# A change to a kernel

A Trainium2 kernel in raw Bass. Each change is traced through the code before it is run; then its result is given, and at the end why.

## The inputs

From the reference program:

~~~python
kernel_name = 'mk_gnn_preln_d2_gnn_r64_388e84'
~~~

The reference program's inputs, by name, type and shape:

~~~text
x: float32 [50000, 256]
src: int32 [12500]
dst: int32 [12500]
edge_attr_64: float32 [12500, 64]
edge_weight: float32 [12500]
L0_gnn_ln_g: float32 [256]
L0_gnn_ln_b: float32 [256]
L0_gnn_Wq: float32 [256, 256]
L0_gnn_bq: float32 [256]
L0_gnn_Wk: float32 [256, 256]
L0_gnn_bk: float32 [256]
L0_gnn_Wv: float32 [256, 256]
L0_gnn_bv: float32 [256]
L0_gnn_Wo: float32 [256, 256]
L0_gnn_bo: float32 [256]
L0_gnn_Wdk: float32 [256, 64]
L0_gnn_bdk: float32 [256]
L0_gnn_Wdv: float32 [256, 64]
L0_gnn_bdv: float32 [256]
L1_gnn_W: float32 [256, 256]
L1_gnn_b: float32 [256]
L1_gnn_W1: float32 [256, 256]
L1_gnn_b1: float32 [256]
L1_gnn_W2: float32 [256, 256]
L1_gnn_b2: float32 [256]
~~~

## The kernel

This version passes the check below. Parts that the changes do not touch are left out, as marked.

~~~python
from contextlib import ExitStack
import concourse.bass as bass
import numpy as np
from concourse import mybir
P = 128
D = 256
R = 64
N = 50000
E = 12500
KC = D // P
EC = -(-E // P)
ET = E - (EC - 1) * P
G = 4
GN = G * P
NG = -(-N // GN)
GT = (N - (NG - 1) * GN) // G
COLS = NG * G
# ... lines 18 to 24 stand in the diff
Q = 4
# ... lines 26 to 34 stand in the diff
F32 = mybir.dt.float32
BF16 = mybir.dt.bfloat16
F16 = mybir.dt.float16
# ... lines 38 to 40 left out
class Step:
    def __init__(self, off, reg=None, unroll=1):
        self.off, self.reg, self.unroll = off, reg, unroll
    def back(self, n):
        return Step(self.off - n, self.reg, self.unroll)
    def within(self, count):
        return self.reg is not None or 0 <= self.off < count
    def past(self, n):
        return self.reg is not None or self.off >= n
    def value(self, add=0, times=1):
        if self.reg is None:
            return (self.off + add) * times
        return self.reg * (self.unroll * times) + (self.off + add) * times
    def slot(self, ring):
        return self.off % ring
    def pair(self):
        return self.off // 2 % 2
    def turns(self, ring, times=16, add=1):
        if self.reg is None:
            return times * (self.off // ring + add)
        return self.reg * (times * (self.unroll // ring)) + times * (self.off // ring + add)
def run_steps(eng, count, depth, unroll, warm, body, start=0, head=None):
    first = -(-(depth + warm) // unroll)
    last = (count - 1) // unroll
    for s in range(start, first * unroll):
        body(Step(s))
    if head is not None:
        eng.addr_align(256, offset=head, max_nops=0)
    with eng.Fori(first, last) as reg:
        for u in range(unroll):
            body(Step(u, reg, unroll))
    for s in range(last * unroll, count + depth):
        body(Step(s))
def build(nc, x, ends, dst, src, edge_attr, edge_weight, columns, qkv_t, qkv_b, wo_in, wd_in, w_in, w1_in, w2_in,
          bo, b2, out):
    ctx = ExitStack()
    with ctx:
        def sb(name, shape, dt=F32):
            return ctx.enter_context(nc.sbuf_tensor(name, shape, dt))
        def ring(name, n, shape, dt=F32):
            return [sb(f"{name}{i}", shape, dt) for i in range(n)]
        def sem(name):
            return ctx.enter_context(nc.semaphore(name))
        def sems(name, n):
            return [sem(f"{name}_{i}") for i in range(n)]
        sums0 = nc.dram_tensor("sums0_dram", (ROWS + P, D), F32).ap()
        sums1 = nc.dram_tensor("sums1_dram", (N + Q * SPARE, D), F32).ap()
        keys = nc.dram_tensor("keys_dram", (EC * P,), F32).ap()
        bank = ctx.enter_context(nc.psum_tensor("bank", [P, 8, 512], F32))
        identity = sb("identity", [P, P])
        earlier = sb("earlier", [P, Q * P])
        before, lower = earlier[:, (Q - 2) * P:], earlier[:, (Q - 1) * P:]
# ... lines 93 to 98 left out
        def place(taken, shape, dt=F32):
# ... lines 100 to 103 left out
            at0 = EC * D - taken[0] - words if taken is early else taken[0]
# ... lines 105 to 114 left out
        def temp(shape, dt=F32):
            return place(early, shape, dt)
        wq_t = temp([P, KC, 3 * D])
        qkv_w = sb("qkv_w", [P, KC, 3 * D])
# ... lines 119 to 132 left out
        ew_f = sb("ew_f", [P, EC])
        node_i = sb("node_i", [P, EC, 2], I32)
        e_key = temp([EC, P], I32)
        e_keyf = temp([EC, P])
        key_i = temp([P, EC, 2], I32)
        key_j = temp([P, EC, 2], I32)
        pkey = temp([P, EC])
        ckey = sb("ckey", [P, EC, 2])
        part_f = sb("part_f", [P, 1])
        valid = sb("valid", [P, EC])
        edge_no = temp([P, EC], I32)
        away = temp([P, EC])
        turns_i = temp([P, EC], I32)
        cut = sb("cut", [P, EC])
# ... lines 147 to 151 left out
        iota_c = sb("iota_c", [P, COLS], F16)
        iota_p = temp([P, P], F16)
        iota_i = temp([P, COLS], I32)
        deg1 = temp([P, COLS])
        root = temp([P, COLS])
        turn = temp([P, COLS])
# ... lines 158 to 165 stand in the diff
        s_fill, s_fill1, s_key, s_keys = sem("s_fill"), sem("s_fill1"), sem("s_key"), sem("s_keys")
        s_hot, s_hotmm, s_pass = sem("s_hot"), sem("s_hotmm"), sem("s_pass")
        s_fillrow, s_tab_sb, s_cos, s_zero = sem("s_fillrow"), sem("s_tab_sb"), sem("s_cos"), sem("s_zero")
        s_deg, s_rsq = sem("s_deg"), sem("s_rsq")
# ... lines 170 to 185 left out
        zT = ring("zT_", 2, [P, 2 * KC, P])
        DS = ring("ds_", 2, [P, 2 * D])
        KD = ring("kd_", 2, [P, D])
        junk = ring("junk_", 2, [P, D])
        junk_e = ring("junk_e_", 2, [P, 2 * P])
        at = ring("at_", 2, [P, 2])
        sa = ring("sa_", 2, [P, 2])
        aa = ring("aa_", 2, [P, 2])
        EQ = [ring(f"eq{i}_", 2, [P, (i + 1) * P]) for i in range(2)]
        MSG = ring("msg_", 2, [P, D])
        ST = ring("stt_", 2, [P, 2, KC, P])
        UB4 = sb("ub4", [P, 4, D])
        cnt = ring("cnt_", 2, [P, 2])
        fst = ring("fst_", 2, [P, 2])
        sidx = sb("sidx", [P, EC], I32)
        m_row, m_attr = sems("m_row", 2), sems("m_attr", 2)
        m_x = sems("m_x", 2)
        (m_st1, m_mv1, m_nm1, m_ve1, m_h, m_st2, m_mv2, m_ve, m_rs, m_nb, m_z, m_keep, m_T, m_zT, m_D, m_kv, m_q,
         m_ds, m_kd, m_at, m_sa, m_aa, m_eq, m_cnt, m_fst, m_idx, m_msg, m_S, m_ST, m_U, m_UB) = [
            sem("m_" + n) for n in ("st1 mv1 nm1 ve1 h st2 mv2 ve rs nb z keep T zT D kv q ds kd at sa aa eq cnt fst "
                                    "idx msg S ST U UB").split()]
        m_sc = sem("m_sc")
# ... lines 208 to 212 left out
        mv = ring("mv_", 2, [P, Q, 2])
        ve = ring("vec_", 2, [P, Q, 1])
        rs = ring("rsc_", 2, [P, Q, 1])
# ... lines 216 to 222 stand in the diff
        found = sb("found", [P, EC])
        picked = [CG[0].rearrange("p a d -> p (a d)")[:, i * COLS:(i + 1) * COLS] for i in range(4)]
# ... lines 225 to 230 stand in the diff
        n_row, n_key, n_c0, n_sc = sems("n_row", 2), sems("n_key", 2), sems("n_c0", 2), sem("n_sc")
        (n_x1, n_st, n_mv, n_ve, n_rs, n_nb, n_h, n_cnt, n_en, n_fst, n_idx, n_U, n_UB, n_ht, n_look,
         n_sel, n_norm, n_root, n_turn) = [
            sem("n_" + n) for n in "x1 st mv ve rs nb h cnt en fst idx U UB ht look sel norm root turn".split()]
        def part(width):
            return place(late, [P, width])
        X = [part(G * D) for _ in range(4)]
        X1 = [part(G * D) for _ in range(8)]
        H = [part(G * D) for _ in range(2)]
        H1 = [part(G * D) for _ in range(2)]
        AG = [part(G * D) for _ in range(2)]
        hT = [part(KC * GN) for _ in range(2)]
        rT = [part(KC * GN) for _ in range(2)]
        ROOMS = -(-late[0] // D)
        assert ROOMS <= Q * (NQ - 2)
# ... lines 246 to 250 left out
        b_ve, b_rs, b_nb = (ring(f"b_{n}_", 2, [P, 2 * G, 1]) for n in ("ve", "rs", "nb"))
# ... lines 252 to 256 left out
        def pass_on(eng, *waits):
            for s, v in waits:
                eng.wait_ge(s, v)
            if not all(isinstance(v, int) for _, v in waits):
                eng.sem_inc(s_pass)
        def group(t, k, parts=P):
            return t[bass.ds(k.value(0, GN), parts * G), :].rearrange("(p j) d -> p (j d)", j=G)
        def parts_of(k):
            return GT if k.reg is None and k.off == NG - 1 else P
        def chunks(k):
            return EC - Q * (NQ - 1) if k.reg is None and k.off == NQ - 1 else Q
        def quad(t, k, *i):
            return t[(slice(None), bass.ds(k.value(0, Q), chunks(k)), *i)]
        def last_quads(messages2, nodes):
            for i in range(AHEAD):
                if i == 0:
                    messages2(Step(NQ))
                if i == 2:
                    messages2(Step(NQ + 1))
                nodes(Step(i))
        def load_pair(eng, k):
            q = k.slot(2)
            if k.within(EP):
                if k.past(2):
                    pass_on(eng, (m_D, k.value(-1, 2)))
                eng.dma_start(aT[q][0:R, :], edge_attr[:, bass.ds(k.value(0, 2 * P), 2 * P)]).then_inc(m_attr[q], 16)
                if k.past(2):
                    pass_on(eng, (m_eq, k.value(-1)))
# ... lines 285 to 290 stand in the diff
            sp.dma_start(node_i[:, :, :], ends).then_inc(s_ends, 16)
            sp.dma_start(ew_f[:, :], edge_weight).then_inc(s_ew, 16)
            sp.dma_start(rows_b, bo.rearrange("(a d) -> a d", a=1).broadcast_to([P, G * D])).then_inc(s_fillrow, 16)
            sp.dma_start(e_dst[:, :], dst.rearrange("(c p) -> c p", p=P)).then_inc(s_rows, 16)
            LATER = 4
            def load_edges(s):
                if s.past(LOADED):
                    load_pair(sp, s)
                k = s.back(LATER)
                if k.within(EP):
                    for i in range(2):
                        sp.dma_start(sums1[bass.ds(k.value(0, 2 * GN) + i * GN, GN), :]
                                     .rearrange("(p j) d -> p (j d)", j=G), rows_0).then_inc(s_fill1, 16)
            assert NG == EC == 2 * EP
            for k in range(2):
                load_pair(sp, Step(k))
            sp.wait_ge(s_fillrow, 16)
            for i in range(NG):
                sp.dma_start(group(sums0, Step(i)), rows_b).then_inc(s_fill, 16)
            sp.dma_start(sums0[ROWS:ROWS + P, :], rows_b[:, 0:D]).then_inc(s_fill, 16)
            sp.wait_ge(s_key, 1)
            sp.dma_start(keys.rearrange("(c p) -> c p", p=P), e_keyf[:, :]).then_inc(s_keys, 16)
# ... lines 313 to 319 stand in the diff
                    wide = chunks(k) * P
                    if k.past(2):
                        pass_on(sp, (n_ht, k.value(-1)))
                    elif not k.past(1):
                        sp.wait_ge(s_keys, 16)
                    sp.dma_start(row_k[k.slot(2)][:, 0:wide],
                                 keys[bass.ds(k.value(0, Q * P), wide)].rearrange("(a e) -> a e", a=1)
                                 .broadcast_to([P, wide])).then_inc(n_key[k.slot(2)], 16)
                    if k.past(2):
                        pass_on(sp, (n_en, k.value(-1)))
                    sp.dma_start(row_s[k.slot(2)][:, 0:wide],
                                 src[bass.ds(k.value(0, Q * P), wide)].rearrange("(a e) -> a e", a=1)
                                 .broadcast_to([P, wide])).then_inc(n_row[k.slot(2)], 16)
            run_steps(sp, NQ, 0, 4, 4, load_src)
            sp.wait_ge(n_h, ROOMS // Q)
            STORE = NODE_STEPS + 1
            def nodes(s):
                k = s
                if k.within(NG):
                    if k.past(4):
                        pass_on(sp, (g_xh, k.value(-3)))
# ... lines 341 to 343 left out
                if k.within(NG):
                    if not k.past(1):
                        sp.wait_ge(n_sc, 16 * EC)
# ... lines 347 to 356 left out
            for q in range(2):
                sp.wait_ge(g_out[q], 16 * ((NG - q + 1) // 2))
        @block.gpsimd
        def _(pool):
            c = [0]
            def link(ins):
                c[0] += 1
                ins.then_inc(s_const, 1)
                pool.wait_ge(s_const, c[0])
# ... lines 366 to 378 left out
            last_row = pool.to_reg(ROWS + P - 1)
# ... lines 380 to 385 left out
            def scatter_add(sums, idx, rows, bound, done):
                pool.indirect_dma_start(sums, bass.IndirectOffsetOnAxis(idx, 0), rows, None,
                                        bounds_check=bound, compute_op=ALU.add).then_inc(done, 16)
            def gather(to, table, idx, bound, done):
                pool.indirect_dma_start(to, None, table, bass.IndirectOffsetOnAxis(idx, 0), bounds_check=bound,
# ... lines 391 to 394 left out
                for k in (2 * p, 2 * p + 1):
                    gather(XS[k % 4], x, node_i[:, k, 1:2], last_node, m_x[p % 2])
                    gather(kept[:, k, :], x, node_i[:, k, 0:1], last_node, m_x[p % 2])
# ... lines 398 to 403 stand in the diff
                    pool.wait_ge(m_idx, k + 1)
                    if k >= 1:
                        pool.wait_ge(m_sc, 32 * k)
# ... lines 407 to 414 stand in the diff
                        pool.wait_ge(m_z, 2 * k - 2)
                    pool.wait_ge(m_ve, k + 1)
                    pool.tensor_tensor(RS[k % 2][:, :, :, :].rearrange("p a b c -> p (a b) c"),
                                       VE[k % 2][:, 1:4, :, :].rearrange("p a b c -> p (a b) c"),
                                       minus_half[:, 0:6].rearrange("p (a b) -> p a b", b=1), ALU.pow).then_inc(m_rs, 1)
            def edges():
                link(pool.tensor_copy(dump_f[:, :], dump_i[:, :]))
                link(pool.tensor_scalar(part_f[:, :], dump_f[:, 0:1], float(-N), None, ALU.add))
# ... lines 423 to 432 left out
            for p in range(EP + SCATTER_LAG):
# ... lines 434 to 436 left out
            pool.wait_ge(m_sc, 16 * EC)
# ... lines 438 to 456 left out
            def nodes(s):
                k = s.back(2)
                if k.within(NG):
# ... lines 460 to 462 left out
                    pool.tensor_tensor(X1[k.slot(8)], X[k.slot(4)], H[k.slot(2)], ALU.add).then_inc(g_xh, 1)
                    pass_on(pool, (g_xh, k.value(1)))
                    pool.dma_start(X1[k.slot(8)][0:parts_of(k), :], group(sums0, k, parts_of(k)),
                                   accum_op=ALU.add).then_inc(g_s0[k.slot(4)], 16)
# ... lines 467 to 472 left out
            run_steps(pool, NG, NODE_STEPS, 8, 4, nodes, start=AHEAD)
        @block.vector
        def _(dve):
            c = [0]
            def link(ins):
                c[0] += 1
                ins.then_inc(s_dve, 1)
                dve.wait_ge(s_dve, c[0])
            link(dve.memset(half_pi[:, :], PI / 2))
            dve.wait_ge(s_const, 1)
            link(dve.tensor_copy(iota_c[:, :], iota_i[:, :]))
            link(dve.tensor_copy(iota_p[:, :], iota_i[:, 0:P]))
# ... lines 485 to 487 left out
            link(dve.tensor_copy(pkey[:, :], key_j[:, :, 1]))
            link(dve.tensor_scalar(key_i[:, :, :], node_i[:, :, :], 9, 2, ALU.logical_shift_right,
                                   ALU.logical_shift_left))
# ... lines 491 to 504 stand in the diff
                link(dve.tensor_scalar(cut[:, :], away[:, :], PI / CUTOFF, None, ALU.mult))
                link(dve.tensor_scalar(turns_i[:, :], cut[:, :], 0.5 / PI, None, ALU.mult))
                link(dve.tensor_copy(away[:, :], turns_i[:, :]))
                link(dve.scalar_tensor_tensor(cut[:, :], away[:, :], -2 * PI, cut[:, :], ALU.mult, ALU.add))
                link(dve.tensor_scalar(away[:, :], cut[:, :], -1.0, None, ALU.mult))
                link(dve.tensor_tensor(cut[:, :], cut[:, :], away[:, :], ALU.max))
                link(dve.tensor_scalar(away[:, :], cut[:, :], -1.0, 2 * PI, ALU.mult, ALU.add))
                link(dve.tensor_tensor(cut[:, :], cut[:, :], away[:, :], ALU.min))
                dve.tensor_scalar(cut[:, :], cut[:, :], 0.0, PI, ALU.max, ALU.min).then_inc(s_cos, 1)
            def cut_off():
                dve.wait_ge(s_cos, 2)
                link(dve.tensor_scalar(cut[:, :], cut[:, :], 0.5, 0.5, ALU.mult, ALU.add))
                link(dve.tensor_scalar(away[:, :], ew_f[:, :], CUTOFF, None, ALU.is_lt))
                link(dve.tensor_tensor(cut[:, :], cut[:, :], away[:, :], ALU.mult))
                link(dve.tensor_tensor(cut[:, :], cut[:, :], valid[:, :], ALU.mult))
            def subtract_first(i, c):
                w = (0, 512)[i]
                wide = min(512, 3 * D - w)
                dve.wait_ge(s_pre_pe, 1)
                link(dve.tensor_tensor(qkv_w[:, c, w:w + wide], qkv_w[:, c, w:w + wide], bank[:, i, 0:wide],
                                       ALU.subtract))
            def bias_row(i):
                w = (0, 512)[i]
                wide = min(512, 3 * D - w)
                link(dve.tensor_tensor(qkv_w[0:1, 0, w:w + wide], rows[:, w:w + wide], bank[0:1, 4 + i, 0:wide],
                                       ALU.add))
            def folded():
                dve.wait_ge(s_pre_pe, 2)
                link(dve.tensor_copy(w01[:, :, :].rearrange("p k d -> p (k d)"), bank[:, 3, :]))
# ... lines 534 to 540 stand in the diff
                dve.wait_ge(s_rsq, 1)
                link(dve.reciprocal(root[:, :], root[:, :]))
                link(dve.tensor_tensor(turn[:, :], root[:, :], root[:, :], ALU.mult))
                link(dve.tensor_tensor(turn[:, :], turn[:, :], deg1[:, :], ALU.mult))
                link(dve.tensor_scalar(turn[:, :], turn[:, :], -0.5, 1.5, ALU.mult, ALU.add))
# ... lines 546 to 563 stand in the diff
                    for i in range(2):
                        dve.bn_stats(st1[q][:, 0, i, :], XS[2 * q + i])
                    for i in range(2):
                        ins = dve.bn_stats(st1[q][:, 1, i, :], kept[:, bass.ds(a.value(0, 2) + i, 1), :]
                                           .rearrange("p a d -> p (a d)"))
                    ins.then_inc(m_st1, 1)
                def key(i):
                    q = m.slot(2)
                    dve.wait_ge(m_kv, m.value(0, 2) + i + 1)
                    dve.wait_ge(m_ds, m.value(0, 2) + i + 1)
                    dve.tensor_tensor(KD[i][:, :], bank[:, 2 + i, 0:D], DS[i][:, 0:D], ALU.mult).then_inc(m_kd, 1)
# ... lines 575 to 582 stand in the diff
                    q = z.slot(2)
                    dve.wait_ge(m_rs, z.value(1))
                    if z.past(2):
# ... lines 586 to 597 left out
                if a.within(EP):
# ... lines 599 to 605 left out
                    dve.tensor_scalar(VE[q][:, 0:2, :, 0], mv1[q][:, :, :, 1], EPS, None, ALU.add).then_inc(m_ve1, 1)
                if z.within(EP):
                    for i in range(2):
                        row = kept[:, bass.ds(z.value(0, 2) + i, 1), :].rearrange("p a d -> p (a d)")
                        ins = dve.scalar_tensor_tensor(row, G2[2 * z.slot(2) + i][:, 1, :],
                                                       RS[z.slot(2)][:, 0, i, :], row, ALU.mult, ALU.add)
                    ins.then_inc(m_keep, 1)
                if m.within(EP):
                    q = m.slot(2)
                    dve.wait_ge(m_row[q], m.turns(2))
                    if m.past(2):
                        dve.wait_ge(m_S, m.value(-1))
                    for i in range(2):
# ... lines 619 to 624 stand in the diff
                    for e in range(2):
# ... lines 626 to 631 stand in the diff
                    dve.tensor_tensor_reduce(junk_e[0][:, 0:P], EQ[0][q][:, :], lower, 1.0, 0.0, ALU.mult, ALU.add,
                                             cnt[q][:, 0:1])
                    dve.tensor_tensor_reduce(junk_e[1][:, :], EQ[1][q][:, :], before, 1.0, 0.0, ALU.mult, ALU.add,
# ... lines 635 to 643 left out
                if m.within(EP):
# ... lines 645 to 647 left out
                    dve.scalar_tensor_tensor(fst[q][:, :], cnt[q][:, :], 0.5, pair_of(off_d, m), ALU.is_lt,
                                             ALU.mult).then_inc(m_fst, 1)
                if g.within(EP):
# ... lines 651 to 653 left out
                    dve.scalar_tensor_tensor(VE[q][:, 2:4, :, 0], VE[q][:, 0:2, :, 0], EPS, mv2[q][:, :, :, 1],
                                             ALU.mult, ALU.add).then_inc(m_ve, 1)
                if m.within(EP):
# ... lines 657 to 695 stand in the diff
            for done, n in ((m_T, EC), (m_q, EC), (m_at, EC), (m_msg, EC)):
                dve.wait_ge(done, n)
            def messages2(s):
                k, a = s, s.back(1)
                q = a.slot(2)
                if a.within(NQ):
                    dve.wait_ge(n_look, a.value(1))
                    for i in range(chunks(a)):
                        ins = dve.scalar_tensor_tensor(
                            picked[i], iota_c[:, :], ckey[:, bass.ds(a.value(0, Q) + i, 1), 0],
                            bank[:, 2 + i, 0:COLS], ALU.is_equal, ALU.mult,
                            accum_out=found[:, bass.ds(a.value(0, Q) + i, 1)])
                    ins.then_inc(n_sel, 1)
                if k.within(NQ):
# ... lines 710 to 713 left out
                    dve.tensor_scalar(HT[k.slot(2)][:, 0:wide], row_k[k.slot(2)][:, 0:wide], part_f[:, 0:1], None,
                                      ALU.is_equal).then_inc(n_ht, 1)
                if a.within(NQ):
# ... lines 717 to 724 left out
                    if a.reg is None and a.off == NQ - 1:
                        dve.wait_ge(n_c0[q], 16 * Q * (a.off // 2) + 16 * n)
                    else:
                        dve.wait_ge(n_c0[q], a.turns(2, 16 * Q))
                    dve.tensor_tensor(quad(kept, a, slice(None)), quad(kept, a, slice(None)), C0[q][:, 0:n, :],
                                      ALU.add).then_inc(n_x1, 1)
                    dve.wait_ge(n_sel, a.value(1))
                    dve.tensor_tensor(quad(norm, a), quad(found, a), quad(ew_f, a), ALU.mult).then_inc(n_norm, 1)
# ... lines 733 to 750 left out
                    dve.tensor_scalar(ve[q][:, 0:n, :], mv[q][:, 0:n, 1:2], EPS, None, ALU.add).then_inc(n_ve, 1)
# ... lines 752 to 767 left out
                    dve.tensor_scalar(turn_q, turn_q, -0.5, 1.5, ALU.mult, ALU.add).then_inc(n_turn, 1)
# ... lines 769 to 776 left out
            def nodes(s):
                a, v, r, t = s, s.back(1), s.back(5), s.back(4)
                z = v.slot(2)
                if v.within(NG + 4):
                    dve.wait_ge(g_rs, v.value(1))
                    if r.within(NG):
                        dve.tensor_tensor(b_rs[z][:, G:2 * G, 0], b_rs[z][:, G:2 * G, 0],
                                          dinv2[:, bass.ds(r.value(0, G), G)], ALU.mult).then_inc(g_rsd, 1)
# ... lines 785 to 788 left out
                if k.within(NG):
                    dve.wait_ge(g_m2, k.value(1))
                    if k.past(2):
                        dve.wait_ge(g_out[k.slot(2)], k.back(2).turns(2))
                    to = 4 + 2 * k.slot(2)
                    dve.tensor_tensor(OUT[k.slot(2)], X1[k.slot(8)],
                                      bank[:, to:to + 2, :].rearrange("p a b -> p (a b)"), ALU.add).then_inc(g_fin, 1)
# ... lines 796 to 803 left out
                if a.within(NG + 4):
# ... lines 805 to 810 left out
                    dve.tensor_scalar(b_ve[a.slot(2)][:, :, :], b_mv[a.slot(2)][:, :, 1:2], EPS, None,
                                      ALU.add).then_inc(g_ve, 1)
                k = s.back(6)
                if k.within(NG):
# ... lines 815 to 818 left out
                    for j in range(G):
                        at0 = slice(j * D, (j + 1) * D)
                        ins = dve.scalar_tensor_tensor(AG[k.slot(2)][:, at0], S1[k.slot(4)][:, at0],
                                                       dinv[:, bass.ds(k.value(0, G) + j, 1)],
                                                       H1[k.slot(2)][:, at0], ALU.mult, ALU.add)
                    ins.then_inc(g_ag, 1)
            last_quads(messages2, nodes)
            run_steps(dve, NG, NODE_STEPS, 8, 4, nodes, start=AHEAD, head=0)
        @block.scalar
        def _(act):
# ... lines 829 to 836 left out
            for k in range(KC):
                ins = act.activation(qkv_w[:, k, :], wq_t[:, k, :], ACT.Copy, scale=g_col[:, k:k + 1])
            ins.then_inc(s_turned, 1)
            def messages(s):
                if s.reg is None and s.off == 3:
# ... lines 842 to 848 stand in the diff
                    k = s.back(4)
                    act.wait_ge(m_T, k.value(0, 2) + i + 1)
                    if k.past(1):
# ... lines 852 to 871 stand in the diff
                    if k.past(1):
                        act.wait_ge(m_msg, k.value(-1, 2) + i + 1)
                    act.activation(DS[i][:, :], bank[:, 1, :], ACT.Silu).then_inc(m_ds, 1)
                if s.back(4).within(EP):
                    silu_d(0)
                if s.reg is None and 2 <= s.off - 3 < LOADED:
                    load_pair(act, s.back(3))
                def scaled(i):
                    k = s.back(3)
# ... lines 881 to 884 left out
                    for e in range(2):
                        ins = act.activation(Z2[i][:, e, 1:D], G2[2 * q + i][:, e, 1:D], ACT.Identity,
                                             bias=nbz[q][:, e, i:i + 1], scale=RS[q][:, 1 + e, i, :])
# ... lines 888 to 893 stand in the diff
                if s.back(4).within(EP):
                    silu_d(1)
                k = s.back(1)
                if k.within(EP):
# ... lines 898 to 902 left out
                    for i in range(2):
                        act.activation(G2[2 * q + i][:, 0, :], XS[2 * q + i], ACT.Relu, bias=nm1[q][:, 0, i:i + 1])
                        ins = act.activation(G2[2 * q + i][:, 1, :], kept[:, bass.ds(k.value(0, 2) + i, 1), :]
                                             .rearrange("p a d -> p (a d)"), ACT.Relu, bias=nm1[q][:, 1, i:i + 1])
                    ins.then_inc(m_h, 1)
                k = s.back(5)
                if k.within(EP):
                    act.wait_ge(m_S, k.value(1))
                    if k.past(2):
# ... lines 912 to 918 stand in the diff
                if a.within(NQ):
                    act.wait_ge(n_ve, a.value(1))
                    if a.past(2):
# ... lines 922 to 926 left out
                    for i in range(n):
                        ins = act.activation(H1e[q][:, i, :], kept[:, bass.ds(a.value(0, Q) + i, 1), :]
# ... lines 929 to 934 left out
                    for i in range(n // 2):
                        ins = act.activation(UB2[q][i].rearrange("p i d -> p (i d)"), bank[:, 6 * q + i, :], ACT.Copy)
                    ins.then_inc(n_UB, 1)
            run_steps(act, NQ, 0, 4, 4, messages2)
            def nodes(s):
                k = s.back(7)
                if k.within(NG):
# ... lines 942 to 944 left out
                    act.activation(hT[k.slot(2)], bank[:, 0:KC, :].rearrange("p c n -> p (c n)"),
                                   ACT.Copy).then_inc(g_hT, 1)
# ... lines 947 to 965 left out
                k = s.back(8)
                if k.within(NG):
# ... lines 968 to 970 left out
                    for c in range(KC):
                        ins = act.activation(rT[k.slot(2)][:, c * GN:(c + 1) * GN], bank[:, 2 + c, :], ACT.Relu,
                                             bias=b01_col[:, c:c + 1])
                    ins.then_inc(g_rT, 1)
                if k.within(NG):
# ... lines 976 to 981 left out
                    act.activation(bank[:, to:to + 2, :].rearrange("p a b -> p (a b)"), b2_rows[:, :],
                                   ACT.Copy).then_inc(g_seed, 1)
            last_quads(messages2, nodes)
            run_steps(act, NG, NODE_STEPS, 8, 4, nodes, start=AHEAD)
# ... lines 986 to 1000 stand in the diff
            for i in range(3):
                for k in range(KC):
                    ins = pe.matmul(bank[0:3, 4 + i // 2, (i % 2) * D:(i % 2 + 1) * D],
                                    b_col[:, k:k + 1].broadcast_to([P, 3]), wq_t[:, k, i * D:(i + 1) * D],
                                    start=(k == 0), stop=(k == KC - 1))
            for i, w in enumerate((0, 512)):
                wide = min(512, 3 * D - w)
                ins = pe.matmul(bank[:, i, 0:wide], first_row[:, :], qkv_w[:, 0, w:w + wide], start=True, stop=True)
            ins.then_inc(s_pre_pe, 1)
            for m in range(KC):
                for k in range(KC):
                    pe.matmul(bank[:, 3, m * D:(m + 1) * D], w_t[:, k, m * P:(m + 1) * P], w1_raw[:, k, :],
                              start=(k == 0), stop=(k == KC - 1))
            for m in range(KC):
                for k in range(KC):
# ... lines 1016 to 1026 stand in the diff
                f = s.back(5)
                u = s.back(6)
                t = s.back(3)
                def turn(k, i):
                    pe.wait_ge(m_z, k.value(0, 2) + i + 1)
                    if i or k.past(1):
                        pe.wait_ge(m_zT, k.value(0, 2) + i)
                    for e in range(2):
                        for c in range(KC):
                            ins = pe.transpose(bank[:, 0, (e * KC + c) * P:(e * KC + c + 1) * P],
                                               Z2[i][:, e, c * P:(c + 1) * P], identity[:, :])
                    ins.then_inc(m_T, 1)
                def project(i):
# ... lines 1040 to 1046 left out
                    pe.matmul(bank[:, 1, :], aT[k.slot(2)][:, i * P:(i + 1) * P], wd_t[:, :], start=True,
                              stop=True).then_inc(m_D, 1)
                    pe.wait_ge(m_zT, k.value(0, 2) + i + 1)
                    if k.past(1):
                        pe.wait_ge(m_msg, k.value(-1, 2) + i + 1)
                    for c in range(KC):
# ... lines 1053 to 1062 stand in the diff
                    project(0)
                    turn(m, 1)
                if f.within(EP):
                    q = f.slot(2)
                    pe.wait_ge(m_msg, f.value(1, 2))
# ... lines 1068 to 1070 left out
                    for c in range(KC):
                        own, rest = MSG[0][:, c * P:(c + 1) * P], MSG[1][:, c * P:(c + 1) * P]
                        pe.matmul(bank[:, 5, c * P:(c + 1) * P], own, EQ[0][q][:, :], start=True, stop=False)
                        pe.matmul(bank[:, 5, c * P:(c + 1) * P], rest, EQ[1][q][:, 0:P], start=False, stop=True)
                        ins = pe.matmul(bank[:, 5, (KC + c) * P:(KC + c + 1) * P], rest, EQ[1][q][:, P:2 * P],
                                        start=True, stop=True)
# ... lines 1077 to 1096 stand in the diff
                    if not k.past(1):
                        for done, n in ((m_msg, EC), (m_at, EC), (m_ST, EP), (m_zT, EC), (m_ds, EC), (m_UB, EP)):
                            pe.wait_ge(done, n)
# ... lines 1100 to 1102 left out
                    for i in range(chunks(k)):
                        ins = pe.matmul(bank[:, 2 + i, 0:COLS], HT[k.slot(2)][:, i * P:(i + 1) * P], dinv[:, :],
                                        start=True, stop=True)
                    ins.then_inc(n_look, 1)
                if a.within(NQ):
# ... lines 1108 to 1112 left out
                    for to in range(n):
                        for i in range(to, n):
                            ins = pe.matmul(bank[:, 6 * q + to // 2, (to % 2) * D:(to % 2 + 1) * D],
                                            EN[q][i][:, to * P:(to + 1) * P], H1e[q][:, i, :], start=(i == to),
# ... lines 1117 to 1206 left out
~~~

## The check

Each version is built for the chip and then run in the instruction-level simulator with its race detector on. The run must end, and the outputs must be finite and agree with the reference within bounds. A version can fail by a data race, a semaphore race, a deadlock, NaN or inf, wrong values, a read of memory that it has not written, or a refusal by the build. The simulator fills memory that was never written with NaN and refuses most reads of bytes that still belong to an earlier tile. The race detector takes semaphore waits and drains, with what follows from them, as order. Queue order serves between TensorE's matmuls and transposes, except in the row-tile case below; on another engine it does not order a compute instruction's write after an earlier compute instruction's read, whatever the distance. It also counts as data races, when nothing orders them, two engines on one PSUM bank and 32-partition quadrant, reads included; two matmuls from different row tiles of one tiling mode into one bank and quadrant; and two Pool instructions in which different Q7 cores both read or both write the same 16 partitions, the cores being counted from each operand's start partition. A wait on an engine's compute instruction covers its earlier compute instructions. Most reads of SBUF or PSUM bytes last written under another tensor's name are refused, padding included.

## Change 1, to the kernel above

~~~diff
--- before.py
+++ after.py
@@ -18,7 +18,6 @@
 ROWS = NG * GN
 assert ROWS - N >= P
 MESSAGE_STEPS = 7
-SCATTER_LAG = 9
 QUAD_STEPS = 2
 NODE_STEPS = 11
 EP = EC // 2
@@ -26,9 +25,11 @@
 NQ = -(-EC // Q)
 SPARE = ROWS - N
 AHEAD = 5
-HOT_FIRST, HOT_LOOPS = 48, 80
-HOT_STEP = 6
-LOADED = 6
+HOT_STEPS = (10, 8, 8, 8, 11, 11, 11, 11, 10, 10)
+HOT_RING = 6
+SCATTER_LAG = 9
+POWER_FIRST = 11
+LOADED = 10
 CUTOFF = 5.0
 EPS = 1e-5
 PI = 3.14159265358979
@@ -158,8 +159,8 @@
         some = temp([P, COLS])
         dinv = sb("dinv", [P, COLS])
         dinv2 = sb("dinv2", [P, COLS])
-        hot_p = [temp([P, P]) for _ in range(4)]
-        hot_c = [temp([P, COLS]) for _ in range(4)]
+        hot_p = [temp([P, P]) for _ in range(HOT_RING)]
+        hot_c = [temp([P, COLS]) for _ in range(HOT_RING)]
         s_ldw, s_rows, s_ends, s_ew, s_qkv = sem("s_ldw"), sem("s_rows"), sem("s_ends"), sem("s_ew"), sem("s_qkv")
         s_edges = sem("s_edges")
         s_const, s_dve, s_pre_pe = sem("s_const"), sem("s_dve"), sem("s_pre_pe")
@@ -216,7 +217,6 @@
         nb = ring("nb_", 2, [P, Q, 1])
         roots, inv, sq = (ring(f"{n}_", 2, [P, Q, 1]) for n in ("roots", "inv", "sq"))
         EN = [[KD[q] if i == 1 else sb(f"en{i}_{q}", [P, (i + 1) * P]) for i in range(Q)] for q in range(2)]
-        UB = [UB4[:, 2 * i:2 * i + 2, :].rearrange("p a d -> p (a d)") for i in range(2)] + [e[3][:, :] for e in EN]
         sidx2 = ring("sidx2_", 4, [P, Q], I32)
         row_k = ring("row_k_", 2, [P, Q * P])
         HT = [z[:, :, :].rearrange("p a d -> p (a d)") for z in Z2]
@@ -225,6 +225,10 @@
         row_s = ring("row_s_", 2, [P, Q * P], I32)
         cnt2 = ring("cnt2_", 2, [P, Q])
         fst2 = ring("fst2_", 2, [P, Q])
+        early_ub = [UB4[:, 2 * i:2 * i + 2, :].rearrange("p a d -> p (a d)") for i in range(2)] + [
+            e[3][:, :] for e in EN] + [t[:, :] for t in row_k] + [t[:, :].bitcast(F32) for t in row_s]
+        def ub_slot(k):
+            return early_ub[k.off if k.reg is None and k.off < 8 else k.slot(4)]
         counted = [t[:, :] for t in DS] + [t[:, :, :].rearrange("p a e -> p (a e)") for t in zT]
         UB2 = [[UB4[:, 0:2, :], UB4[:, 2:4, :]],
                [t[:, :, :, :].rearrange("p i c e -> p (i c e)").rearrange("p (i d) -> p i d", d=D) for t in ST]]
@@ -285,6 +289,9 @@
                 eng.dma_start(row_d[q][:, :],
                               dst[bass.ds(k.value(0, 2 * P), 2 * P)].rearrange("(a e) -> a e", a=1)
                               .broadcast_to([P, 2 * P])).then_inc(m_row[q], 16)
+        def hots(step):
+            return range(sum(HOT_STEPS[:step]), sum(HOT_STEPS[:step + 1]))
+        assert sum(HOT_STEPS) == EC
         block = ctx.enter_context(nc.Block())
         @block.sync
         def _(sp):
@@ -313,7 +320,7 @@
             sp.wait_ge(s_zero, 1)
             for i in range(1, Q):
                 sp.dma_start(sums1[N + i * SPARE:N + i * SPARE + P, :], rows_0[:, 0:D]).then_inc(s_fill1, 16)
-            run_steps(sp, EP, LATER, 2, 2, load_edges, start=LATER)
+            run_steps(sp, EP, LATER, 2, LOADED - LATER, load_edges, start=LATER)
             def load_src(s):
                 k = s
                 if k.within(NQ):
@@ -398,6 +405,8 @@
             def messages(p):
                 if p < EP:
                     gather_x(p)
+                if p < POWER_FIRST:
+                    power(p - 2)
                 k = p - SCATTER_LAG
                 if 0 <= k < EP:
                     pool.wait_ge(m_UB, k + 1)
@@ -407,8 +416,11 @@
                     else:
                         pool.wait_ge(s_fill, 16 * (NG + 1))
                     for i in range(2):
-                        scatter_add(sums0, sidx[:, 2 * k + i:2 * k + i + 1], UB[k % 4][:, i * D:(i + 1) * D], last_row, m_sc)
-                k = p - 2
+                        scatter_add(sums0, sidx[:, 2 * k + i:2 * k + i + 1], ub_slot(Step(k))[:, i * D:(i + 1) * D],
+                                    last_row, m_sc)
+                if p >= POWER_FIRST:
+                    power(p - 2)
+            def power(k):
                 if 0 <= k < EP:
                     if k >= 2:
                         pool.wait_ge(m_keep, k - 1)
@@ -491,14 +503,12 @@
             link(dve.tensor_scalar(key_j[:, :, :], node_i[:, :, :], G - 1, None, ALU.bitwise_and))
             link(dve.tensor_tensor(ckey[:, :, :], key_i[:, :, :], key_j[:, :, :], ALU.add))
             dve.wait_ge(s_ew, 16)
-            def col(t, k, *i):
-                return t[(slice(None), bass.ds(k.value(0), 1), *i)]
             def hot(k):
-                q = k.slot(4)
-                if k.past(4):
-                    dve.wait_ge(s_hotmm, k.value(-3))
-                dve.tensor_scalar(hot_p[q][:, :], iota_p[:, :], col(pkey, k), col(ew_f, k), ALU.is_equal, ALU.mult)
-                dve.tensor_scalar(hot_c[q][:, :], iota_c[:, :], col(ckey, k, 1), None, ALU.is_equal).then_inc(s_hot, 1)
+                q = k % HOT_RING
+                if k >= HOT_RING:
+                    dve.wait_ge(s_hotmm, k - HOT_RING + 1)
+                dve.tensor_scalar(hot_p[q][:, :], iota_p[:, :], pkey[:, k:k + 1], ew_f[:, k:k + 1], ALU.is_equal, ALU.mult)
+                dve.tensor_scalar(hot_c[q][:, :], iota_c[:, :], ckey[:, k:k + 1, 1], None, ALU.is_equal).then_inc(s_hot, 1)
             def cosine():
                 link(dve.tensor_scalar(away[:, :], ew_f[:, :], -1.0, None, ALU.mult))
                 link(dve.tensor_tensor(away[:, :], away[:, :], ew_f[:, :], ALU.max))
@@ -534,7 +544,7 @@
                 dve.tensor_tensor(b01_col[:, :], b1_col, bank[:, 2, 0:KC], ALU.add).then_inc(s_ready, 1)
             def degrees():
                 dve.wait_ge(s_hotmm, EC)
-                link(dve.tensor_scalar(deg1[:, :], bank[:, 6, 0:COLS], 1.0, None, ALU.add))
+                link(dve.tensor_scalar(deg1[:, :], bank[:, 7, 0:COLS], 1.0, None, ALU.add))
                 link(dve.tensor_scalar(some[:, :], deg1[:, :], 0.0, None, ALU.is_gt))
                 dve.tensor_scalar(deg1[:, :], deg1[:, :], 1e-30, None, ALU.max).then_inc(s_deg, 1)
             def inverse_roots():
@@ -546,18 +556,16 @@
                 link(dve.tensor_tensor(root[:, :], root[:, :], turn[:, :], ALU.mult))
                 link(dve.tensor_tensor(dinv[:, :], root[:, :], some[:, :], ALU.mult))
                 dve.tensor_tensor(dinv2[:, :], dinv[:, :], dinv[:, :], ALU.mult).then_inc(s_tab_sb, 1)
-            for k in range(4):
-                hot(Step(k))
+            for k in hots(0):
+                hot(k)
             for i in range(2):
                 link(dve.memset(aT[i][R:R + 1, :], 1.0))
                 link(dve.memset(Z2[i][:, :, 0:1], 1.0))
-            with dve.Fori(1, HOT_LOOPS // 4) as reg:
-                for u in range(4):
-                    hot(Step(u, reg, 4))
             def pair_of(t, k, *i):
                 return t[(slice(None), bass.ds(k.value(0, 2), 2), *i)]
             def messages(s):
-                a, g, z, m = s.back(1), s.back(2), s.back(3), s.back(4)
+                a, g, z, m, f = s.back(1), s.back(2), s.back(3), s.back(4), s.back(5)
+                own = hots(s.off) if s.reg is None and s.off > 0 else ()
                 if a.within(EP):
                     q = a.slot(2)
                     dve.wait_ge(m_x[q], a.turns(2, 64))
@@ -575,8 +583,20 @@
                 def attend(i):
                     dve.wait_ge(m_q, m.value(0, 2) + i + 1)
                     dve.wait_ge(m_kd, m.value(0, 2) + i + 1)
-                    dve.tensor_tensor_reduce(junk[i][:, :], bank[:, 4 + 3 * i, 0:D], KD[i][:, :], 1.0, 0.0,
+                    dve.tensor_tensor_reduce(junk[i][:, :], bank[:, 4, i * D:(i + 1) * D], KD[i][:, :], 1.0, 0.0,
                                              ALU.mult, ALU.add, at[m.slot(2)][:, i:i + 1]).then_inc(m_at, 1)
+                def message(k, i):
+                    q = k.slot(2)
+                    dve.wait_ge(m_sa, k.value(0, 2) + i + 1)
+                    dve.tensor_tensor(aa[q][:, i:i + 1], sa[q][:, i:i + 1], cut[:, bass.ds(k.value(0, 2) + i, 1)],
+                                      ALU.mult).then_inc(m_aa, 1)
+                    dve.wait_ge(m_aa, k.value(0, 2) + i + 1)
+                    if k.past(1):
+                        dve.wait_ge(m_S, k.value(0))
+                    dve.scalar_tensor_tensor(MSG[i][:, :], bank[:, 2 + i, D:2 * D], aa[q][:, i:i + 1],
+                                             DS[i][:, D:2 * D], ALU.mult, ALU.mult).then_inc(m_msg, 1)
+                if f.within(EP):
+                    message(f, 1)
                 if m.within(EP):
                     key(0)
                 if z.within(EP):
@@ -619,6 +639,7 @@
                         ins = dve.tensor_scalar(EQ[i][q][:, :], row_d[q][:, 0:(i + 1) * P],
                                                 dst_f[:, bass.ds(m.value(0, 2) + i, 1)], None, ALU.is_equal)
                     ins.then_inc(m_eq, 1)
+                    message(m, 0)
                 if g.within(EP):
                     q = g.slot(2)
                     dve.wait_ge(m_h, g.value(1))
@@ -626,6 +647,8 @@
                         for i in range(2):
                             ins = dve.bn_stats(st2[q][:, e, i, :], G2[2 * q + i][:, e, :])
                     ins.then_inc(m_st2, 1)
+                for j in own[:HOT_RING]:
+                    hot(j)
                 if m.within(EP):
                     q = m.slot(2)
                     dve.wait_ge(m_eq, m.value(1))
@@ -657,39 +680,30 @@
                     q = m.slot(2)
                     dve.wait_ge(m_fst, m.value(1))
                     dve.tensor_tensor(pair_of(sidx, m), fst[q][:, :], dump_f[:, 0:2], ALU.add).then_inc(m_idx, 1)
-                    dve.wait_ge(m_sa, m.value(1))
-                    dve.tensor_tensor(aa[q][:, :], sa[q][:, :], pair_of(cut, m), ALU.mult).then_inc(m_aa, 1)
-                    dve.wait_ge(m_aa, m.value(1))
-                    if m.past(1):
-                        dve.wait_ge(m_S, m.value(0))
-                    for i in range(2):
-                        dve.scalar_tensor_tensor(MSG[i][:, :], bank[:, 2 + i, D:2 * D], aa[q][:, i:i + 1],
-                                                 DS[i][:, D:2 * D], ALU.mult, ALU.mult).then_inc(m_msg, 1)
-                if s.reg is None and 1 <= s.off <= 3:
-                    at0 = HOT_LOOPS + HOT_STEP * (s.off - 1)
-                    for k in range(at0, min(at0 + HOT_STEP, EC)):
-                        hot(Step(k))
-                        j = k - at0
-                        if s.off == 1 and j < 4:
-                            subtract_first(j // 2, j % 2)
-                        if s.off == 2 and j < 2:
-                            bias_row(j)
-                        if s.off == 2 and j == 3:
-                            folded()
+                if s.reg is None and s.off == 2:
+                    for j in range(4):
+                        subtract_first(j // 2, j % 2)
+                if s.reg is None and s.off == 3:
+                    for j in range(2):
+                        bias_row(j)
+                    folded()
+                for j in own[HOT_RING:]:
+                    hot(j)
                 if s.reg is None and s.off == 2:
                     cosine()
                 if s.reg is None and s.off == 3:
                     dve.memset(fill_0, 0.0).then_inc(s_zero, 1)
-                    degrees()
                     dve.wait_ge(s_edges, 1)
                     cut_off()
                     dve.wait_ge(s_rows, 16)
                     link(dve.tensor_scalar(e_key[:, :], e_dst[:, :], 2, P - 1, ALU.logical_shift_right,
                                            ALU.bitwise_and))
                     dve.tensor_copy(e_keyf[:, :], e_key[:, :]).then_inc(s_key, 1)
-                if s.reg is None and s.off == 5:
+                if s.reg is None and s.off == len(HOT_STEPS):
+                    degrees()
+                if s.reg is None and s.off == len(HOT_STEPS) + 2:
                     inverse_roots()
-            run_steps(dve, EP, MESSAGE_STEPS, 2, 2, messages)
+            run_steps(dve, EP, MESSAGE_STEPS, 2, 6, messages)
             dve.wait_ge(m_keep, EP)
             dve.wait_ge(s_fill, 16 * (NG + 1))
             dve.wait_ge(s_fill1, 16 * (NG + Q - 1))
@@ -842,7 +856,7 @@
                     act.wait_ge(s_cos, 1)
                     act.wait_ge(s_dve, 1)
                     act.activation(cut[:, :], cut[:, :], ACT.Sin, bias=half_pi[:, 0:1], scale=-1.0).then_inc(s_cos, 1)
-                if s.reg is None and s.off == 4:
+                if s.reg is None and s.off == len(HOT_STEPS) + 1:
                     act.wait_ge(s_deg, 1)
                     act.activation(root[:, :], deg1[:, :], ACT.Sqrt).then_inc(s_rsq, 1)
                 def turned(i):
@@ -852,20 +866,21 @@
                         act.wait_ge(m_q, k.value(-1, 2) + i + 1)
                     act.activation(zT[i][:, :, :].rearrange("p a e -> p (a e)"), bank[:, 0, :],
                                    ACT.Copy).then_inc(m_zT, 1)
+                def attended(k, i):
+                    act.wait_ge(m_at, k.value(0, 2) + i + 1)
+                    if k.past(2):
+                        act.wait_ge(m_aa, k.value(-2, 2) + i + 1)
+                    act.activation(sa[k.slot(2)][:, i:i + 1], at[k.slot(2)][:, i:i + 1], ACT.Silu).then_inc(m_sa, 1)
                 if s.back(4).within(EP):
                     turned(0)
-                k = s.back(5)
-                if k.within(EP):
-                    act.wait_ge(m_at, k.value(1, 2))
-                    if k.past(2):
-                        act.wait_ge(m_aa, k.value(-1))
-                    act.activation(sa[k.slot(2)][:, :], at[k.slot(2)][:, :], ACT.Silu).then_inc(m_sa, 1)
+                if s.back(5).within(EP):
+                    attended(s.back(5), 1)
                 k = s.back(7)
                 if k.within(EP):
                     act.wait_ge(m_U, k.value(1))
-                    if k.past(4):
+                    if k.past(8):
                         act.wait_ge(m_sc, k.value(-3, 32))
-                    act.activation(UB[k.slot(4)], bank[:, 6, :], ACT.Copy).then_inc(m_UB, 1)
+                    act.activation(ub_slot(k), bank[:, 6, :], ACT.Copy).then_inc(m_UB, 1)
                 def silu_d(i):
                     k = s.back(4)
                     act.wait_ge(m_D, k.value(0, 2) + i + 1)
@@ -888,6 +903,7 @@
                     ins.then_inc(m_z, 1)
                 if s.back(4).within(EP):
                     turned(1)
+                    attended(s.back(4), 0)
                 if s.back(3).within(EP):
                     scaled(0)
                     scaled(1)
@@ -912,7 +928,7 @@
                         act.wait_ge(m_U, k.value(-1))
                     act.activation(ST[k.slot(2)][:, :, :, :].rearrange("p a k e -> p (a k e)"), bank[:, 5, :],
                                    ACT.Copy).then_inc(m_ST, 1)
-            run_steps(act, EP, MESSAGE_STEPS, 4, 4, messages)
+            run_steps(act, EP, MESSAGE_STEPS, 4, 9, messages)
             def messages2(s):
                 a = s.back(1)
                 q, n = a.slot(2), chunks(a)
@@ -986,15 +1002,12 @@
         @block.tensor
         def _(pe):
             def hot(k):
-                q = k.slot(4)
-                pe.wait_ge(s_hot, k.value(1))
-                first, last = k.reg is None and k.off == 0, k.reg is None and k.off == EC - 1
-                pe.matmul(bank[:, 6, 0:COLS], hot_p[q][:, :], hot_c[q][:, :], start=first, stop=last).then_inc(s_hotmm, 1)
-            for k in range(4):
-                hot(Step(k))
-            with pe.Fori(1, HOT_FIRST // 4) as reg:
-                for u in range(4):
-                    hot(Step(u, reg, 4))
+                pe.wait_ge(s_hot, k + 1)
+                pe.matmul(bank[:, 7, 0:COLS], hot_p[k % HOT_RING][:, :], hot_c[k % HOT_RING][:, :], start=k == 0,
+                          stop=k == EC - 1).then_inc(s_hotmm, 1)
+            for step in range(2):
+                for k in hots(step):
+                    hot(k)
             pe.wait_ge(s_ldw, 96)
             pe.wait_ge(s_const, 10)
             pe.wait_ge(s_turned, 1)
@@ -1016,11 +1029,6 @@
                     ins = pe.matmul(bank[:, 2, m:m + 1], w1_raw[:, k, m * P:(m + 1) * P], b0_col[:, k:k + 1],
                                     start=(k == 0), stop=(k == KC - 1))
             ins.then_inc(s_pre_pe, 1)
-            with pe.Fori(HOT_FIRST // 4, HOT_LOOPS // 4) as reg:
-                for u in range(4):
-                    hot(Step(u, reg, 4))
-            for k in range(HOT_LOOPS, EC):
-                hot(Step(k))
             pe.wait_ge(s_const, 8)
             def messages(s):
                 m = s.back(4)
@@ -1053,10 +1061,10 @@
                         ins = pe.matmul(bank[:, 2 + i, :], zT[i][:, c, :], qkv_w[:, c, D:3 * D], start=(c == 0),
                                         stop=(c == KC - 1))
                     ins.then_inc(m_kv, 1)
-                    if k.past(1):
-                        pe.wait_ge(m_at, k.value(-1, 2) + i + 1)
+                    if i or k.past(1):
+                        pe.wait_ge(m_at, k.value(0, 2) + i)
                     for c in range(KC):
-                        ins = pe.matmul(bank[:, 4 + 3 * i, 0:D], zT[i][:, KC + c, :], qkv_w[:, c, 0:D],
+                        ins = pe.matmul(bank[:, 4, i * D:(i + 1) * D], zT[i][:, KC + c, :], qkv_w[:, c, 0:D],
                                         start=(c == 0), stop=(c == KC - 1))
                     ins.then_inc(m_q, 1)
                 if m.within(EP):
@@ -1077,20 +1085,21 @@
                     ins.then_inc(m_S, 1)
                 if m.within(EP):
                     project(1)
+                if s.reg is None and s.off >= 2:
+                    for k in hots(s.off):
+                        hot(k)
+                if t.within(EP):
+                    turn(t, 0)
                 if u.within(EP):
                     pe.wait_ge(m_ST, u.value(1))
                     if u.past(1):
                         pe.wait_ge(m_UB, u.value(0))
-                    else:
-                        pe.wait_ge(s_deg, 1)
                     for i in range(2):
                         for c in range(KC):
                             ins = pe.matmul(bank[:, 6, i * D:(i + 1) * D], ST[u.slot(2)][:, i, c, :], wo_t[:, c, :],
                                             start=(c == 0), stop=(c == KC - 1))
                     ins.then_inc(m_U, 1)
-                if t.within(EP):
-                    turn(t, 0)
-            run_steps(pe, EP, MESSAGE_STEPS, 2, 2, messages)
+            run_steps(pe, EP, MESSAGE_STEPS, 2, 6, messages)
             def messages2(s):
                 k, a = s, s.back(1)
                 if k.within(NQ):
~~~

### Trace

Step 1. The diff in order.
- Constants: HOT_STEPS, HOT_RING 6, POWER_FIRST 11, LOADED 10; SCATTER_LAG stays 9.
- `hot_p`, `hot_c` rings go from 4 to 6.
- UB becomes `early_ub` (8 slots, adding row_k and row_s) with `ub_slot`.
- `hots(step)` is added; the SP warm-up becomes LOADED - LATER = 6.
- Pool: `power` moves before or after the scatter.
- DVE: `hot` takes ints; the degree sum moves from bank 6 to bank 7; `message(k, i)` is split per chunk; `subtract_first`, `bias_row` and `folded` move to steps 2 and 3; `degrees` moves to step 10 and `inverse_roots` to 12.
- ACT: `attended(k, i)`, root at step 11, UB wait past 8, warm 9.
- PE: hots inside the steps, both q products in bank 4, `turn(t, 0)` before U, the s_deg wait removed.

Step 2. Counts. EC = 98, EP = 49, COLS = 392. 10+8+8+8+44+10+10 = 98, so the assert holds. DVE and PE: first = ceil(13/2) = 7, so steps 0..13 are static, 14..47 loop, 48..55 static. Steps 10 and 12 are reached once. ACT: first = ceil(16/4) = 4, so 0..15 are static and step 11 exists. In the tail, `hots(48)` is range(98, 98), empty. SP: first = 5, static 4..9, and loads start at 10. ACT loads 2..9 at steps 5..12. Every pair is loaded once.

Step 3. Hot ring. `dve.wait_ge(s_hotmm, k - HOT_RING + 1)`: the middle six of step 2 are 18..23 and wait up to 18; PE has done 0..17 before its preamble. Then 24, 25 wait 19, 20, from PE step 2. In step 4, 34..39 wait up to 34, all from PE step 3; 40..44 wait 35..39, from PE step 4, which by then has s_hot up to 40. Step 9 ends with 97. Each ring reuse waits for matmul k-6. No cycle appears: the first six need only the previous step's matmuls.

Step 4. Does the late fold race with PE? `bias_row` and `folded` now close DVE step 3, while `turn(t, 0)` in PE step 3 needs only m_z, which derives from earlier in DVE step 3. PE then reaches qkv_w and banks 2..4 in step 4. But PE step 3 first runs hots 26..33, and 32, 33 are `own[HOT_RING:]`, issued after `folded()`. `pe.wait_ge(s_hot, k + 1)` with 34 therefore covers the writes to qkv_w and the DVE reads of banks 0..5. For `subtract_first`, s_pre_pe 1 comes from the PE preamble, which needs hots 0..17 only, so step 2 does not block.

Step 5. Bank 7. The group starts at k = 0 and stops at 97. The printed preamble uses banks 0..5, and U uses 6. `degrees` waits s_hotmm 98 before reading bank 7. The messages no longer touch 7, and messages2 writes it much later. With the degree sum gone from bank 6, the s_deg wait before U has nothing to guard.

Step 6. Bank 4 shared by two chunks. For k = 0, i = 1, PE waits m_at 1, so `attend(0)` has read; for k = 1, i = 0, it waits 2, and i = 1 waits 3. start clears the bank's bits only after the other product is complete, and no DVE read coincides with a write. PE's kv(1) comes before that wait.

Step 7. KD reuse on the same engine. `key(0)` of k follows m_kv of a matmul issued after PE waited m_msg 2k-1, itself after `attend(0)` of k-1. `key(1)` of k follows kv(1), after PE waited m_at 2k. Both reads are ordered before the writes.

Step 8. `message(k, i)`. Increments of m_sa, m_aa and m_msg run 2k+1, 2k+2 in order: (k,0) in step k+4, (k,1) at the start of step k+5. Overwriting MSG[i] waits m_S k, the S of k-1. S(k-1) waits m_msg 2k, given by `message(f, 1)` earlier in the same DVE step. sa waits m_aa of k-2. aa is rewritten after m_sa of k, behind m_at and m_q of k, behind m_msg of k-1: ordered. DS is read after `key` waited m_ds, and its overwrite waits m_msg. cut is finished in step 3 through `link`. The calls of `attend` stand in omitted lines; `message(m, 0)` needs `attend(0)` ahead of it, and that placement is not visible.

Step 9. Possible cycle in one step, say 20. DVE `message(f, 1)` needs ACT `attended(15, 1)`, which is behind `turned(0)` of 16, needing PE's turn of step 19 and m_z from ACT step 19. ACT then needs U(13) of PE step 19; U(13) needs ST(13) and UB(12), both earlier ACT steps. `attended(16, 0)` needs DVE `attend(0)`, whose PE product needs, within this step, zT(0) only. PE S(15) needs message(15,1). No backward edge closes.

Step 10. UB slots. ACT k = 0..7 use 0..7 statically; k = 8 at step 15 is static, slot 0; the loop begins at k = 9 with (u-7) % 4, which is 1. Pool uses `Step(k)`, the same map. For k = 8, m_sc >= 160 means scatters 0..4 landed, so slot 0 is free; k = 12 waits 288, scatter 8. Widths are 512 words in UB4 halves, e[3], row_k and row_s; row_s is int32 bitcast to the same size, under the same name.

Step 11. Who protects row_k and row_s from SP's first `load_src`? Its own printed wait is s_keys. But SP has passed `load_pair` 48 with `(m_D, k.value(-1, 2))` = 94, a PE increment after `project(0)` of k = 46 waited m_zT from ACT step 50. ACT at step 18 (k = 11) already waited m_sc 256, scatters 0..7 complete. The DMA write follows those reads transitively.

Step 12. Pool. p = 9, 10 run power(7), power(8), then scatters 0, 1; p = 11 runs scatter 2, needing m_UB 3 from ACT step 9, then power(9), first needed by ACT and DVE step 12. Every power index 0..48 is issued once. Scatter 4 (p = 13) needs ACT step 11, and ACT step 15 needs scatter 4: no cycle.

Step 13. Loads. ACT's load k = 9 at step 12 waits D and EQ of k = 7, done in step 11 of PE and DVE. SP's load 10 waits m_D 18 and m_eq 9, after the loads of pair 8 were consumed, so the shared m_attr and m_row stay ordered.

Step 14. Temps lie at the top of the 25088-word region. The printed ones total about 7700 words, so even with several thousand hidden words they reach down only to about chunk 55, gathered near p = 27. Last use is DVE step 12. The gathers' own XS wait stands in omitted lines, yet power(k) waits on m_ve k+1, so pool at p = 27 follows DVE step 26 at least nearly. Two more ring entries add 1040 words, about four chunks.

Step 15. Weighing. No fault was found in the printed lines. Remaining doubts are omitted callers of `col` or `UB`, the position of `attend`, and the bitcast. The riskiest new access is PE's read of qkv_w in step 4 against the late `bias_row`; `pe.wait_ge(s_hot, k + 1)` for hot 33 closes it. The forecast is that this version passes.

Verdict before the run: it passes the check (chance of passing: 80 in 100).

### Result

The version passed the check. It also gave the right result on a Trainium2 chip.

## Why change 1 passed

A near version failed with a data race:

~~~text
PsumBankConflict: PSUM bank conflict (core 0): DVE READ(bank) and the earlier PE WRITE(bank) both use PSUM bank 4, partitions 0-31, and nothing orders them: the earlier instruction is PE instruction #68 and engine DVE is only synchronized with PE instructions through #59.
Prior Instruction I-7695 :  PE Matmult out=[dt.float32@bank_set+2304:[[4096, 128], [1, 256]]] in=[dt.float32@qkv_w_set+768:[[1536, 128], [1, 256]], dt.float32@zT_1_set+384:[[512, 128], [1, 128]]] start_tensor_calc=False stop_tensor_calc=True tile_size=(128, 128) tile_position=(0, 0)  update:S[m_q]++1
[cut]
~~~

From that version to this one:

~~~diff
--- before.py
+++ after.py
@@ -1062,6 +1062,6 @@
                                         stop=(c == KC - 1))
                     ins.then_inc(m_kv, 1)
-                    if k.past(1):
-                        pe.wait_ge(m_at, k.value(-1, 2) + i + 1)
+                    if i or k.past(1):
+                        pe.wait_ge(m_at, k.value(0, 2) + i)
                     for c in range(KC):
                         ins = pe.matmul(bank[:, 4, i * D:(i + 1) * D], zT[i][:, KC + c, :], qkv_w[:, c, 0:D],
~~~

The two q products now share one PSUM bank: `attend` reads `bank[:, 4, i * D:(i + 1) * D]`, and the matmul writes the same halves. Disjoint columns do not help. The check counts two engines on one bank and 32-partition quadrant as a race, and the Trainium skill's PSUM page says such a pair raises an error on the chip.

So PE may start product i = 1 of pair k only after `attend(0)` of k has read. `pe.wait_ge(m_at, k.value(0, 2) + i)` waits for 2k + 1 there, and for 2k at i = 0, which covers `attend(1)` of k-1. At k = 0, i = 1 it waits for 1. `if i or k.past(1)` leaves only the very first product without a wait. In the other direction, `attend` waits for `m_q`.

The near version waited for `k.value(-1, 2) + i + 1`, which is 2k at i = 1: one read too few, and no wait at all at k = 0. Its message names that write: offset 2304 is 4 × 512 + 256, the second half of bank 4, with `zT_1` as operand and an update of `m_q`. The DVE read is likely `attend(0)`, known to follow PE only through #59 while the write is #68. Those two lines are the whole difference, so the wait is what prevents the conflict.

The trace in hindsight. Step 6 decided it: it took the shared bank 4, ran the `m_at` waits as 1, 2, 3 and closed both directions. Step 15 ranked the late `bias_row` against PE's read of `qkv_w` as riskiest, but the near version broke at the bank 4 wait that step 6 had closed. 

Step 8 rested on the unseen calls of `attend`, step 14 on hidden temps and the gathers' unseen wait, and step 15 kept doubts about callers of `col` and `UB` and about the bitcast. The pass settles these for the simulated run, and the chip gave the right result too.

To carry over. When two products that had separate PSUM banks are moved into halves of one bank, recount the writer's wait: where one half may be read before the other is written, as here, each write must wait for the other half's latest read, including within the first pair, since disjoint columns do not separate two engines.
